# A change to a kernel

A Trainium2 kernel in raw Bass. Each change is traced through the code before it is run; then its result is given, and at the end why.

## The inputs

From the reference program:

~~~python
kernel_name = 'mk_adj_preln_d1_adj_128_a03a24'
_drawn_inputs = setup_inputs
def setup_inputs(seed: int = 0):
    np.random.seed(seed)
    _w = jnp.asarray
    def _rec_inputs():
        import jax
        import jax.numpy as jnp
        _gk = jax.random.key(seed)
        x = -0.000929 + 1 * jax.random.normal(jax.random.fold_in(_gk, 1), (8192, 128), jnp.float32)
        _a = jax.random.bernoulli(jax.random.fold_in(_gk, 2), 0.000976562, (8192, 8192))
        _a = jnp.logical_or(_a, jnp.eye(8192, dtype=bool))
        _af = _a.astype(jnp.float32)
        _af = _af * jax.random.uniform(jax.random.fold_in(_gk, 3), (8192, 8192), jnp.float32, 0.05, 1e+09)
        adj = _af
        return x, adj
    x, adj = _rec_inputs()
    def _L0_gnn_setup():
        import jax, jax.numpy as jnp
        import numpy as np
        N, F_IN, F_OUT, H = (8192, 128, 128, 4)
        NEG = -1000000000.0
        key = jax.random.key(seed)
        k1, k2, k3, k4, k5 = jax.random.split(key, 5)
        x = jax.random.normal(k1, (N, F_IN), dtype=jnp.float32)
        edge = jax.random.uniform(k2, (N, N)) < 0.05
        mask = jnp.where(edge, 0.0, NEG).astype(jnp.float32)
        def xavier(k, shape, fan_in, fan_out):
            lim = float(np.sqrt(6.0 / (fan_in + fan_out)))
            return jax.random.uniform(k, shape, minval=-lim, maxval=lim, dtype=jnp.float32)
        W = xavier(k3, (H, F_IN, F_OUT), F_IN, F_OUT)
        a_src = xavier(k4, (H, F_OUT), F_OUT, 1)
        a_tgt = xavier(k5, (H, F_OUT), F_OUT, 1)
        return {'x': x, 'mask': mask, 'W': W, 'a_src': a_src, 'a_tgt': a_tgt}
    _L0_gnn_all = _L0_gnn_setup()
    _L0_gnn_in = {k: v for k, v in _L0_gnn_all.items() if k in ('W', 'a_src', 'a_tgt', )}
    del _L0_gnn_all
    return {
        "x": x,
        "adj": adj,
        "L0_gnn_W": _L0_gnn_in["W"],
        "L0_gnn_a_src": _L0_gnn_in["a_src"],
        "L0_gnn_a_tgt": _L0_gnn_in["a_tgt"],
    }
def setup_inputs(seed=0):
    import zlib
    import numpy as np
    out = dict(_drawn_inputs(seed))
    spreads = {}
    factors = {}
    for name, (base, spread) in spreads.items():
        noise = np.random.default_rng([zlib.crc32(name.encode()), seed]).standard_normal(out[name].shape)
        drawn = base * np.exp(spread * noise) if base else spread * noise
        out[name] = jnp.asarray(drawn.astype(out[name].dtype))
    for name, factor in factors.items():
        out[name] = (out[name] * factor).astype(out[name].dtype)
    return out
~~~

## The kernel

This version passes the check below. Parts that the changes do not touch are left out, as marked.

~~~python
import math
from contextlib import ExitStack
import concourse.bass as bass
from concourse import mybir
P = 128
F32 = mybir.dt.float32
I32 = mybir.dt.int32
U32 = mybir.dt.uint32
ALU = mybir.AluOpType
ACT = mybir.ActivationFunctionType
AX = mybir.AxisListType
EPS = 1e-5
SLOPE = 0.2
KAPPA = 2.0 ** -5
GAP = 16.5 / KAPPA
UNDERFLOW = 105.0
ROUNDING = 2.0 ** -22
PART = 0.25
E_BIAS = -1.0 - 2.0 * math.log(2.0)
class Arena:
    def __init__(self, tensor, start=0):
        self.tensor, self.at = tensor, start
    def take(self, dims, dt=F32):
        words = 1
        for d in dims:
            words *= d
        assert self.at + words <= self.tensor.shape[1], (self.at, words)
        v = self.tensor[:, self.at:self.at + words]
        self.at += words
        if dt != F32:
            v = v.bitcast(dt)
        names = "abcd"[:len(dims)]
        if len(dims) > 1:
            v = v.rearrange("p (" + " ".join(names) + ") -> p " + " ".join(names),
                            **{n: d for n, d in zip(names, dims)})
        return v
def gat_kernel(nc, x, adj, W, a_src, a_tgt, out):
    N, F = x.shape
    H, _, O = W.shape
    NT = N // P
    CH = 8
    NC = NT // CH
    assert F == P and O == P and H * O == 512 and NT % (2 * CH) == 0
    with ExitStack() as ctx:
        def sb(name, shape, dt=F32):
            return ctx.enter_context(nc.sbuf_tensor(name, shape, dt))
        c = dict(N=N, F=F, H=H, O=O, NT=NT, CH=CH, NC=NC)
        c["w_sb"] = sb("w_sb", [P, H, O])
        c["wst"] = sb("wst", [P, 2 * H])
        c["ident"] = sb("ident", [P, P])
        c["ones"] = sb("ones", [P, P])
        c["mean"] = sb("mean", [P, NT])
        c["rstd"] = sb("rstd", [P, NT])
        c["nmr"] = sb("nmr", [P, NT])
        c["flag"] = sb("flag", [1, 1], I32)
        c["arena"] = sb("arena", [P, 52200])
        c["x_t"] = x.rearrange("(t p) f -> p t f", p=P)
        c["out_t"] = out.rearrange("(t p) f -> p t f", p=P)
        c["adj_t"] = adj.rearrange("(t p) j -> p t j", p=P)
        c["adj_r"] = adj.rearrange("(r p t) j -> r p t j", p=P, t=8)
        c["psum"] = [ctx.enter_context(nc.psum_tensor(f"ps{b}", [P, 1024], F32)) for b in range(4)]
        peaked_path(nc, ctx, c, W, a_src, a_tgt, dense_path(nc, ctx, c))
def peaked_path(nc, ctx, c, W, a_src, a_tgt, dense):
    N, F, H, O, NT = (c[k] for k in ("N", "F", "H", "O", "NT"))
    w_sb, wst, ident, ones, mean, rstd, nmr, flag = (
        c[k] for k in ("w_sb", "wst", "ident", "ones", "mean", "rstd", "nmr", "flag"))
    x_t, out_t, adj_r = (c[k] for k in ("x_t", "out_t", "adj_r"))
    NP = 4
    PT = NT // NP
    G = 8
    RT = NT // G
    RC = RT * P
    NQ = 3
    WIDE = NQ * P
    BODY = 3
    WIDTHS = [1] + [NQ] * 20 + [2, 1]
    STRIPS = len(WIDTHS)
    LOOP_END = BODY * 6
    RING = 12
    AHEAD = RING - G
    LEAD = 3
    FRONT = [(0, 0), (1, 0), (2, 0), (0, 1), (1, 1), (0, 2), (2, 1), (1, 2), (2, 2)]
    assert sum(WIDTHS) == NT and BODY * G % RING == 0
    assert all(n == NQ for n in WIDTHS[1:LOOP_END])
    F1 = F + 1
    LAST_SLOT = 8
    XT = NT // (RING - LAST_SLOT)
    QUAD = 4
    PAIRS = NT // 2
    def sem(name):
        return ctx.enter_context(nc.semaphore(name))
    sums = nc.dram_tensor("sums", [N + P, F], F32).ap()
    sums_t = sums.rearrange("(t p) f -> p t f", p=P)
    sums_rows = sums.rearrange("(p t) f -> p (t f)", p=P)
    ZERO = (N + P) // P * F // 13
    A = Arena(c["arena"])
    h = A.take([NT, F1])
    S0 = A.at
    ring = A.take([RING, RT * WIDE])
    acc = A.take([RT * WIDE])
    place = A.take([RC])
    range_at = A.take([G])
    dummy = A.take([1])
    first = A.take([1])
    cert = A.take([BODY, NQ, G + 1])
    hist = A.take([NT, G + 1])
    cmx = A.take([BODY, NQ])
    in_range = A.take([BODY, NQ])
    junk = A.take([NQ, G])
    base = A.take([NQ])
    found = A.take([NQ])
    idx = A.take([BODY, NQ])
    same = A.take([NQ, P])
    later = A.take([NQ])
    target = A.take([BODY, NQ], U32)
    rows = A.take([BODY, NQ, F1])
    zero = rows.rearrange("p i q f -> p (i q f)")[:, 0:ZERO]
    small = A.take([4])
    bad = A.take([4])
    tot = A.take([NT])
    wsq = A.take([2 * H])
    flag_f = A.take([1])
    half = A.take([NT])
    var = A.take([NT])
    e_bias = A.take([1])
    part = A.take([1])
    B = Arena(c["arena"], S0 + (RING - 1) * RT * WIDE)
    a_row = B.take([2, H, O])
    a_w = B.take([2, H, O])
    stats = B.take([NT, 6])
    assert B.at <= S0 + RING * RT * WIDE
    D = Arena(c["arena"], S0)
    agg = D.take([NT, F])
    osb = D.take([NT, O])
    w_part = D.take([H, O])
    stage = D.take([2, QUAD * P])
    m = D.take([4, 2, H, O])
    s1 = D.take([4, 2, O])
    assert D.at <= S0 + LAST_SLOT * RT * WIDE
    e, s2, x_rows = [], [], []
    for b in range(RING - LAST_SLOT):
        X = Arena(c["arena"], S0 + (LAST_SLOT + b) * RT * WIDE)
        if b < 2:
            e.append(X.take([2, H, O]))
        else:
            s2 += [X.take([2, 2, O]), X.take([2, 2, O])]
        x_rows.append(X.take([XT, O]))
        assert X.at <= S0 + (LAST_SLOT + b + 1) * RT * WIDE
    turned_ps = [c["psum"][b][:, :].rearrange("p (t i) -> p t i", i=P) for b in range(2)]
    cells_ps = c["psum"][2]
    idx_ps = c["psum"][3][:, 0:NQ * P].rearrange("p (q i) -> p q i", i=P)
    sum_ps = c["psum"][3][:, 512:512 + NQ * F1].rearrange("p (q f) -> p q f", f=F1)
    v_ps = [c["psum"][b][:, :].rearrange("p (t h o) -> p t h o", t=2, h=H) for b in range(3)]
    agg_ps = [c["psum"][3][:, b * QUAD * P:(b + 1) * QUAD * P] for b in range(2)]
    check_ps = c["psum"][3][:, 512:1024]
    a_ps = c["psum"][3][:, :].rearrange("p (k h o) -> p k h o", k=2, h=H)
    s_w = sem("weights_landed")
    s_a = sem("attention_rows_landed")
    s_spread = sem("attention_rows_spread")
    s_x = [sem(f"x{i}_landed") for i in range(NP)]
    s_ones = sem("ones_set")
    s_ident = sem("ident_set")
    s_zero = sem("zero_set")
    s_const = sem("constants_set")
    s_cleared = sem("sums_cleared")
    s_weight = sem("weights_of_columns")
    s_first = sem("least_weight_of_later")
# ... lines 168 to 201 left out
    t_fa = sem("tail_h_filled_by_scalar")
    t_fd = sem("tail_h_filled_by_vector")
    t_p = sem("tail_v")
    t_e = sem("tail_exp")
    t_m = sem("tail_elu")
    t_s2 = sem("tail_two_heads")
    t_s1 = sem("tail_head_sum")
    t_h2 = sem("tail_two_heads_of_last")
    t_h1 = sem("tail_head_sum_of_last")
    t_o = sem("tail_rows")
    t_out = sem("tail_stored")
    g_d = sem("check_vector")
    g_n = sem("check_norms")
    g_b = sem("check_turned")
    d_begin = sem("peaked_path_done")
    def number(g, i):
        return g * BODY + i
    def former_of(g, i):
        return (g, i - 1) if i else (g - 1, BODY - 1)
    def latter_of(g, i):
        return (g, i + 1) if i + 1 < BODY else (g + 1, 0)
    def known(g):
        return isinstance(g, int)
    def first_strip(g, i):
        return known(g) and number(g, i) == 0
    def last_strip(g, i):
        return known(g) and number(g, i) == STRIPS - 1
    def subs(g, i):
        return WIDTHS[number(g, i)] if known(g) else NQ
    def split(g, i):
        return subs(g, i) == NQ and (not known(g) or number(g, i) >= 2)
    def sets_to(g, i):
        return sum(WIDTHS[:number(g, i)]) if known(g) else number(g, i) * NQ - (NQ - WIDTHS[0])
    def strips_of(engine, body):
        for i in range(BODY):
            body(0, i)
        with engine.Fori(1, LOOP_END // BODY) as g:
            for i in range(BODY):
                body(g, i)
        for Q in range(LOOP_END, STRIPS):
            body(Q // BODY, Q % BODY)
    def slot(i, r):
        return (i * G + r) % RING
    def landed(g, i, r):
        return g * (16 * BODY * G // RING) + 16 * ((i * G + r) // RING + 1)
    def wait_landed(engine, g, i, r):
        if last_strip(g, i):
            engine.wait_ge(f_end[r], 16)
        else:
            engine.wait_ge(f_in[slot(i, r)], landed(g, i, r))
    def piece(g, i, r):
        nq = subs(g, i)
        if last_strip(g, i):
            return ring[:, slot(former_of(g, i)[1], r), RT * (WIDE - P):RT * WIDE].rearrange("p (t j) -> p t j", t=RT)
        return ring[:, slot(i, r), 0:RT * nq * P].rearrange("p (t j) -> p t j", t=RT)
    def acc_of(nq):
        return acc[:, 0:RT * nq * P].rearrange("p (t j) -> p t j", t=RT)
    def order(nq):
        if nq == 1:
            return [(r, 0) for r in range(G)]
        if nq == NQ:
            return FRONT + [(r, q) for r in range(LEAD, G) for q in range(nq)]
        return [(r, q) for q in range(nq) for r in range(LEAD)] + [(r, q) for r in range(LEAD, G) for q in range(nq)]
    def at(g, i, n):
        return sets_to(g, i) * G + n
    def turned_before(g, i, r):
        old = r - AHEAD if r >= AHEAD else r - AHEAD + G
        prior = former_of(g, i) if r >= AHEAD else former_of(*former_of(g, i))
        last = max(n for n, (rr, _) in enumerate(order(subs(*prior))) if rr == old)
        return at(*prior, last + 1)
    def flag_of(engine):
        return engine.value_load(flag[0:1, 0:1], min_val=0, max_val=1)
    def h_of(w):
        return h[:, 2 * w:2 * w + 2, 0:F].unsqueeze(2).to_broadcast([P, 2, H, O])
    def added_before(engine, g, i):
        if not known(g) or number(g, i) > 1:
            engine.wait_ge(f_added, sets_to(*former_of(g, i)) * 16)
    def index_at(g, i):
        if known(g) and number(g, i) in SOON:
            return SOON[number(g, i)]
        nq = subs(g, i)
        return IDX_AT[nq], SUM_AT[nq], COPY_AT[nq]
    IDX_AT = {1: 1, 2: 2, 3: 8}
    SUM_AT = {1: 2, 2: 4, 3: 13}
    COPY_AT = {1: 2, 2: 4, 3: 15}
    SOON = {STRIPS - 3: (6, 9, 10)}
    NEXT_AT = {STRIPS - 3: NQ * G - 1, STRIPS - 2: 13}
    CHECKS = 20
    WARM = 15
    OPENED = {2: 1, 0: 2, 1: 3}
    with nc.Block() as block:
        @block.sync
        def _(sp):
            def load_x():
                for i in range(NP):
                    sp.dma_start(h[:, i * PT:(i + 1) * PT, 0:F], x_t[:, i * PT:(i + 1) * PT, :]).then_inc(s_x[i], 16)
            def clear_sums():
                sp.wait_ge(s_zero, 1)
                sp.dma_start(sums_rows, zero.unsqueeze(1).to_broadcast([P, 13, ZERO])).then_inc(s_cleared, 16)
            def strip(g, i):
                nq, Q = subs(g, i), number(g, i)
                for r in range(G):
                    cols = bass.ds(sets_to(g, i) * P, nq * P)
                    if last_strip(g, i):
                        sp.dma_start(piece(g, i, r), adj_r[r, :, :, cols]).then_inc(f_end[r], 16)
                        continue
                    if not (known(g) and Q * G + r < RING):
                        sp.wait_ge(f_turn, turned_before(g, i, r))
                    elif slot(i, r) == RING - 1:
                        sp.wait_ge(s_set, 3)
                        sp.wait_ge(s_stat, 1)
                    sp.dma_start(piece(g, i, r), adj_r[r, :, :, cols]).then_inc(f_in[slot(i, r)], 16)
                if known(g) and Q == 0:
                    load_x()
                if known(g) and Q == 1:
                    clear_sums()
            strips_of(sp, strip)
            sp.wait_ge(f_added, NT * 16)
            sp.dma_start(agg[:, 0:QUAD, :], sums_t[:, 0:QUAD, :]).then_inc(t_agg[G], 16)
            sp.dma_start(agg[:, QUAD:RT, :], sums_t[:, QUAD:RT, :]).then_inc(t_agg[0], 16)
            for k in range(1, G):
                sp.dma_start(agg[:, k * RT:(k + 1) * RT, :], sums_t[:, k * RT:(k + 1) * RT, :]).then_inc(t_agg[k], 16)
                if k % 2 == 1:
                    sp.dma_start(x_rows[k // 2], x_t[:, k // 2 * XT:(k // 2 + 1) * XT, :]).then_inc(t_x[k // 2], 16)
            sp.wait_ge(g_d, CHECKS)
            go = flag_of(sp)
            stores = [(k * QUAD, (k + 1) * QUAD) for k in range(NT // QUAD - 1)] + [(NT - 4, NT - 2), (NT - 2, NT)]
            for t0, t1 in stores:
                sp.wait_ge(t_o, t1 // 2)
                sp.dma_start(out_t[:, t0:t1, :], osb[:, t0:t1, :]).then_inc(t_out, 16)
            with sp.If(go > 0):
                sp.wait_ge(t_out, 16 * len(stores))
                sp.sem_inc(d_begin, 1)
                dense["sync"](sp)
            sp.wait_ge(t_out, 16 * len(stores))
        @block.gpsimd
        def _(pool):
            pool.memset(zero, 0.0).then_inc(s_zero, 1)
            pool.memset(ones[:, :], 1.0).then_inc(s_ones, 1)
            pool.wait_ge(s_ones, 1)
            pool.affine_select(ident[:, :], ones[:, :], pattern=[[-1, P]], compare_op=ALU.is_equal,
                               fill=0.0, base=0, channel_multiplier=1).then_inc(s_ident, 1)
            pool.iota(place, [[1, RT], [RT, P]], 0, 0, allow_small_or_imprecise_dtypes=True)
            pool.iota(range_at, [[RC, G]], 0, 0, allow_small_or_imprecise_dtypes=True)
            pool.iota(first, [[0, 1]], -P // 2, 1, allow_small_or_imprecise_dtypes=True)
            pool.iota(dummy, [[0, 1]], N, 1, allow_small_or_imprecise_dtypes=True).then_inc(s_const, 1)
            pool.sem_inc(f_kept, BODY)
            pool.memset(part, PART)
            pool.memset(e_bias, E_BIAS).then_inc(s_const, 1)
            def former(g, i):
                nq, Q = subs(g, i), number(g, i)
                if not last_strip(g, i):
                    pool.wait_ge(f_exp, at(g, i, nq * G) + 2)
                    pool.tensor_copy(hist[:, bass.ds(sets_to(g, i), nq), :], cert[:, i, 0:nq, :]).then_inc(f_kept, 1)
                pool.wait_ge(f_rows, Q + 1)
                pool.wait_ge(f_target, Q + 1)
                for q in range(nq):
                    if not (first_strip(g, i) and q == 0):
                        pool.wait_ge(f_added, (sets_to(g, i) + q) * 16)
                    pool.sem_inc(w_pool, 1)
                    pool.indirect_dma_start(sums, bass.IndirectOffsetOnAxis(target[:, i, q:q + 1], 0), rows[:, i, q, 0:F],
                                            None, compute_op=ALU.add).then_inc(f_added, 16)
            def strip(g, i):
                if not first_strip(g, i):
                    former(*former_of(g, i))
            pool.wait_ge(s_cleared, 16)
            strips_of(pool, strip)
            former((STRIPS - 1) // BODY, (STRIPS - 1) % BODY)
            for w in range(PAIRS - 1):
                pool.wait_ge(t_m, w + 1)
                if w >= 4:
                    pool.wait_ge(t_s1, w - 3)
# ... lines 374 to 379 left out
        def _(pe):
            def turn_maxima(g, i, q):
                nq, s = subs(g, i), sets_to(g, i) + q
                pe.wait_ge(f_max, s + 1)
                if not (first_strip(g, i) and q == 0):
                    pe.wait_ge(f_up, s)
                for u in range(RT):
                    mm = pe.transpose(cells_ps[:, u * P:(u + 1) * P], acc_of(nq)[:, u, q * P:(q + 1) * P], ident[:, :])
                mm.then_inc(f_mt, 1)
            def turn_idx(g, i):
                pe.wait_ge(f_idx, number(g, i) + 1)
                for q in range(subs(g, i)):
                    mm = pe.transpose(idx_ps[:, q, :], idx[:, i, q:q + 1].to_broadcast([P, P]), ident[:, :])
                mm.then_inc(f_idt, 1)
            def sum_same(g, i):
                Q = number(g, i)
                pe.wait_ge(f_same, Q + 1)
                if first_strip(g, i):
                    pe.wait_ge(f_h, NT)
                else:
                    pe.wait_ge(f_rows, Q)
                for q in range(subs(g, i)):
                    mm = pe.matmul(sum_ps[:, q, :], same[:, q, :],
                                   h[:, bass.ds(sets_to(g, i) + q, 1), :].rearrange("p t f -> p (t f)"),
                                   start=True, stop=True)
                mm.then_inc(f_sum, 1)
            def turn_chunk(g, i, n):
                nq = subs(g, i)
                r, q = order(nq)[n]
                pe.wait_ge(f_exp, at(g, i, n) + 1)
                if q == 0:
                    wait_landed(pe, g, i, r)
                for m in range(RT):
                    mm = pe.transpose(turned_ps[n % 2][:, m, :], piece(g, i, r)[:, m, q * P:(q + 1) * P], ident[:, :])
                mm.then_inc(f_turn, 1)
            def strip(g, i):
                nq, Q = subs(g, i), number(g, i)
                if not known(g) or Q not in [S + 1 for S in NEXT_AT]:
                    turn_maxima(g, i, 0)
                for n in range(nq * G):
                    if n % LEAD == LEAD - 1 and n // LEAD + 1 < nq:
                        turn_maxima(g, i, n // LEAD + 1)
                    turn_chunk(g, i, n)
                    if not first_strip(g, i):
                        if n == index_at(g, i)[0]:
                            turn_idx(*former_of(g, i))
                        if n == index_at(g, i)[1]:
                            sum_same(*former_of(g, i))
                    if known(g) and Q in NEXT_AT and n == NEXT_AT[Q]:
                        turn_maxima(*latter_of(g, i), 0)
            def turn_sums(k):
                if k == 0:
                    pe.wait_ge(t_agg[G], 16)
                elif k == 1 or k * QUAD % RT == 0:
                    pe.wait_ge(t_agg[k * QUAD // RT], 16)
                if k >= 2:
                    pe.wait_ge(t_stage, k - 1)
                for u in range(QUAD):
                    mm = pe.transpose(agg_ps[k % 2][:, u * P:(u + 1) * P], agg[:, k * QUAD + u, :], ident[:, :])
                mm.then_inc(t_turn, 1)
            def project(w):
                k = w * 2 // QUAD
                pe.wait_ge(t_stage, k + 1)
                if w % 3 == 2:
                    pe.wait_ge(t_fd, w // 3 + 1)
                else:
                    pe.wait_ge(t_fa, w // 3 * 2 + w % 3 + 1)
                for i in range(2):
                    at = (w * 2 + i) % QUAD * P
                    mm = pe.matmul(v_ps[w % 3][:, i], stage[:, k % 2, at:at + P], w_part, start=False, stop=True,
                                   skip_group_check=True)
                mm.then_inc(t_p, 1)
            def open_banks(b):
                for i in range(2):
                    mm = pe.matmul(v_ps[b][:, i], ident[:, :], w_sb[:, :, :], start=True, stop=True)
                mm.then_inc(t_open, 1)
            pe.wait_ge(s_ones, 1)
            pe.wait_ge(s_a, 32)
            for k in range(2):
                mm = pe.matmul(a_ps[:, k], ones[0:1, :], a_row[0:1, k], start=True, stop=True)
            mm.then_inc(s_spread, 1)
            pe.wait_ge(s_ident, 1)
            strips_of(pe, strip)
            pe.wait_ge(f_up, NT)
            open_banks(2)
            turn_idx((STRIPS - 1) // BODY, (STRIPS - 1) % BODY)
            sum_same((STRIPS - 1) // BODY, (STRIPS - 1) % BODY)
            pe.wait_ge(f_exp, NT * G + 2)
            open_banks(0)
            open_banks(1)
            pe.wait_ge(f_rows, STRIPS)
            pe.wait_ge(g_d, 1)
            pe.matmul(check_ps[:, 0:2 * H], ones[:, :], wsq[:, :], start=True, stop=True).then_inc(g_n, 1)
            pe.wait_ge(g_d, CHECKS - 2)
            pe.transpose(check_ps[0:1, 0:P], bad[:, 0:1], ident[:, :]).then_inc(g_b, 1)
            pe.wait_ge(f_added, NT * 16)
            for n in range(WARM):
                pe.transpose(agg_ps[0][:, n % QUAD * P:(n % QUAD + 1) * P], ident[:, :], ident[:, :])
            turn_sums(0)
            pe.wait_ge(g_d, CHECKS)
            turn_sums(1)
            pe.wait_ge(t_part, 1)
            for k in range(NT // QUAD):
                for w in range(k * QUAD // 2, (k + 1) * QUAD // 2):
                    project(w)
                if k + 2 < NT // QUAD:
                    turn_sums(k + 2)
            go = flag_of(pe)
            with pe.If(go > 0):
                pe.wait_ge(d_begin, 1)
                dense["tensor"](pe)
        @block.scalar
        def _(act):
            def strip(g, i):
                nq, Q = subs(g, i), number(g, i)
                seen = set()
                for n, (r, q) in enumerate(order(nq)):
                    if q not in seen:
                        seen.add(q)
                        act.wait_ge(f_nb, sets_to(g, i) + q + 1)
                    act.wait_ge(f_turn, at(g, i, n) + 1)
                    act.activation(turned_ps[n % 2], turned_ps[n % 2], ACT.Exp, scale=KAPPA, bias=cert[:, i, q, G:G + 1],
                                   accum_out=cert[:, i, q, r:r + 1]).then_inc(f_exp, 1)
                    if not first_strip(g, i) and n == index_at(g, i)[2]:
                        copy_sum(*former_of(g, i))
                if first_strip(g, i):
                    layer_norm()
            def layer_norm():
                act.wait_ge(s_stat, 3)
                act.activation(half[:, :], var[:, :], ACT.Sqrt).then_inc(s_sqrt, 1)
                act.wait_ge(s_stat, 5)
                with act.Fori(0, NT) as t:
                    tile = h[:, bass.ds(t, 1), 0:F].rearrange("p t f -> p (t f)")
                    act.activation(tile, tile, ACT.Relu, scale=rstd[:, bass.ds(t, 1)],
                                   bias=nmr[:, bass.ds(t, 1)]).then_inc(f_h, 1)
            def copy_sum(g, i):
                nq = subs(g, i)
                act.wait_ge(f_sum, number(g, i) + 1)
                added_before(act, g, i)
                act.copy(rows[:, i, 0:nq, :], sum_ps[:, 0:nq, :]).then_inc(f_rows, 1)
            def stage_sums(k):
                act.wait_ge(t_turn, k + 1)
                if k >= 2:
                    act.wait_ge(t_p, (k - 1) * QUAD // 2)
                act.copy(stage[:, k % 2, :], agg_ps[k % 2]).then_inc(t_stage, 1)
            def fill(w):
                act.wait_ge(t_open, OPENED[w % 3])
                if w >= 3:
                    act.wait_ge(t_m, w - 2)
                act.activation(v_ps[w % 3], h_of(w), ACT.Relu, scale=PART, bias=part).then_inc(t_fa, 1)
            act.dma_start(a_row[0:1, 0], a_src.rearrange("(k h) o -> k h o", k=1)).then_inc(s_a, 16)
            act.dma_start(a_row[0:1, 1], a_tgt.rearrange("(k h) o -> k h o", k=1)).then_inc(s_a, 16)
            act.dma_start(w_sb[:, :, :], W.rearrange("h f o -> f h o")).then_inc(s_w, 16)
            act.sem_inc(f_exp, 2)
            act.wait_ge(s_const, 1)
            act.activation(h[:, :, F], first.to_broadcast([P, NT]), ACT.Exp, scale=-1.0).then_inc(s_weight, 1)
            strips_of(act, strip)
            copy_sum((STRIPS - 1) // BODY, (STRIPS - 1) % BODY)
            act.wait_ge(f_turn, NT * G)
            act.wait_ge(s_const, 2)
            act.activation(w_part, w_sb[:, :, :], ACT.Copy, scale=PART).then_inc(t_part, 1)
            fill(0)
            fill(1)
            stage_sums(0)
            stage_sums(1)
            for w in range(PAIRS):
                act.wait_ge(t_p, w + 1)
                if w >= 2:
                    act.wait_ge(t_m, w - 1)
                act.activation(e[w % 2], v_ps[w % 3], ACT.Exp, scale=1.0 / PART, bias=e_bias).then_inc(t_e, 1)
                k = w * 2 // QUAD + 2
                if (w + 2) % 3 != 2 and 3 <= w + 2 < PAIRS:
                    fill(w + 2)
                if w % 2 == 1 and k < NT // QUAD:
                    stage_sums(k)
            act.wait_ge(g_d, CHECKS)
            go = flag_of(act)
            with act.If(go > 0):
                act.wait_ge(d_begin, 1)
                dense["scalar"](act)
        @block.vector
        def _(dve):
            def piece_max(g, i, r):
                nq, Q = subs(g, i), number(g, i)
                if r == 1:
                    cols = slice(P if split(g, i) else 0, nq * P)
                    wait_landed(dve, g, i, 0)
                    wait_landed(dve, g, i, 1)
                    dve.tensor_tensor(acc_of(nq)[:, :, cols], piece(g, i, 0)[:, :, cols], piece(g, i, 1)[:, :, cols],
                                      ALU.max).then_inc(f_acc, 1)
                else:
                    wait_landed(dve, g, i, r)
                    if r == 2 and split(g, i):
                        dve.wait_ge(f_acc0, Q - 1)
                    dve.wait_ge(f_acc, Q * (G - 2) + r - 1)
                    dve.tensor_tensor(acc_of(nq), acc_of(nq), piece(g, i, r), ALU.max).then_inc(f_acc, 1)
            def first_set_max(g, i):
                nq = subs(g, i)
                wait_landed(dve, g, i, 0)
                wait_landed(dve, g, i, 1)
                dve.tensor_tensor(acc_of(nq)[:, :, 0:P], piece(g, i, 0)[:, :, 0:P], piece(g, i, 1)[:, :, 0:P],
                                  ALU.max).then_inc(f_acc0, 1)
            def last_max(g, i, q):
                nq, Q = subs(g, i), number(g, i)
                cols = slice(q * P, (q + 1) * P)
                if q == 0:
                    wait_landed(dve, g, i, G - 1)
                    dve.wait_ge(f_acc, (Q + 1) * (G - 2))
                dve.tensor_tensor(acc_of(nq)[:, :, cols], acc_of(nq)[:, :, cols], piece(g, i, G - 1)[:, :, cols],
                                  ALU.max).then_inc(f_max, 1)
            def column_max(g, i, q):
                Q = number(g, i)
                s = sets_to(g, i) + q
                dve.wait_ge(f_mt, s + 1)
                dve.tensor_reduce(cmx[:, i, q:q + 1], cells_ps[:, :], AX.X, ALU.max).then_inc(f_mx, 1)
                if q == 0:
                    dve.wait_ge(f_kept, Q + 1)
                dve.wait_ge(f_mx, s + 1)
                dve.tensor_scalar(cert[:, i, q, G:G + 1], cmx[:, i, q:q + 1], -KAPPA, None, ALU.mult).then_inc(f_nb, 1)
                dve.scalar_tensor_tensor(cells_ps[:, :], cells_ps[:, :], cmx[:, i, q:q + 1], place,
                                         ALU.is_equal, ALU.mult, accum_out=in_range[:, i, q:q + 1]).then_inc(f_up, 1)
            def find_rows(g, i):
                nq, Q = subs(g, i), number(g, i)
                dve.wait_ge(f_exp, at(g, i, nq * G) + 2)
                dve.scalar_tensor_tensor(junk[:, 0:nq, :], cert[:, i, 0:nq, 0:G], 0.5,
                                         range_at.unsqueeze(1).to_broadcast([P, nq, G]),
                                         ALU.is_ge, ALU.mult).then_inc(f_hit, 1)
                dve.wait_ge(f_hit, Q + 1)
                dve.tensor_reduce(base[:, 0:nq], junk[:, 0:nq, :], AX.X, ALU.add).then_inc(f_base, 1)
                dve.wait_ge(f_base, Q + 1)
                dve.wait_ge(f_up, sets_to(g, i) + nq)
                dve.tensor_tensor(found[:, 0:nq], base[:, 0:nq], in_range[:, i, 0:nq], ALU.add).then_inc(f_found, 1)
                dve.wait_ge(f_found, Q + 1)
                dve.tensor_scalar(idx[:, i, 0:nq], found[:, 0:nq], N - 1.0, None, ALU.min).then_inc(f_idx, 1)
            def find_same(g, i):
                nq, Q = subs(g, i), number(g, i)
                dve.wait_ge(f_idt, Q + 1)
                if not first_strip(g, i):
                    dve.wait_ge(f_sum, Q)
                dve.tensor_tensor(same[:, 0:nq, :], idx_ps[:, 0:nq, :],
                                  idx[:, i, 0:nq].unsqueeze(2).to_broadcast([P, nq, P]), ALU.is_equal).then_inc(f_same, 1)
            def find_target(g, i):
                nq, Q = subs(g, i), number(g, i)
                dve.wait_ge(f_rows, Q + 1)
                dve.tensor_scalar(later[:, 0:nq], rows[:, i, 0:nq, F], first, dummy, ALU.is_ge, ALU.mult).then_inc(f_later, 1)
                added_before(dve, g, i)
                dve.wait_ge(f_later, Q + 1)
                dve.tensor_tensor(target[:, i, 0:nq], later[:, 0:nq], idx[:, i, 0:nq], ALU.max).then_inc(f_target, 1)
            def layer_norm():
                for i in range(NP):
                    dve.wait_ge(s_x[i], 16)
                    for t in range(i * PT, (i + 1) * PT):
                        ins = dve.bn_stats(stats[:, t, :], h[:, t, 0:F])
                ins.then_inc(s_set, 1)
                dve.wait_ge(s_set, 1)
                me, qe, mo, qo = (stats[:, :, i] for i in (1, 2, 4, 5))
                dve.tensor_tensor(mean[:, :], me, mo, ALU.add)
                dve.tensor_tensor(half, me, mo, ALU.subtract)
                dve.tensor_tensor(var, qe, qo, ALU.add).then_inc(s_stat, 1)
                dve.wait_ge(s_stat, 1)
                dve.tensor_scalar(mean[:, :], mean[:, :], 0.5, None, ALU.mult)
                dve.tensor_scalar(var, var, 1.0 / F, EPS, ALU.mult, ALU.add)
                dve.scalar_tensor_tensor(half, half, 0.25, half, ALU.mult, ALU.mult).then_inc(s_stat, 1)
                dve.wait_ge(s_stat, 2)
                dve.tensor_tensor(var, var, half, ALU.add).then_inc(s_stat, 1)
                dve.wait_ge(s_const, 1)
                dve.wait_ge(s_weight, 1)
                dve.tensor_scalar(first, h[:, 0, F:F1], 2.5, None, ALU.mult).then_inc(s_first, 1)
                dve.wait_ge(s_w, 16)
                dve.wait_ge(s_spread, 1)
                for k in range(2):
                    ins = dve.tensor_tensor(a_w[:, k], w_sb[:, :, :], a_ps[:, k], ALU.mult)
                ins.then_inc(s_set, 1)
                dve.wait_ge(s_set, 2)
                dve.tensor_reduce(wst[:, :].rearrange("p (k h) -> p k h", k=2), a_w, AX.X, ALU.add).then_inc(s_set, 1)
                dve.wait_ge(s_set, 3)
                dve.tensor_tensor(wsq, wst[:, :], wst[:, :], ALU.mult).then_inc(g_d, 1)
                dve.wait_ge(s_sqrt, 1)
                dve.reciprocal(rstd[:, :], half).then_inc(s_stat, 1)
                dve.wait_ge(s_stat, 4)
                dve.scalar_tensor_tensor(nmr[:, :], mean[:, :], -1.0, rstd[:, :], ALU.mult, ALU.mult).then_inc(s_stat, 1)
                dve.wait_ge(s_first, 1)
            def strip(g, i):
                nq = subs(g, i)
                after, before = latter_of(g, i), former_of(g, i)
                last_max(g, i, 0)
                for q in range(nq):
                    if q + 1 < nq:
                        last_max(g, i, q + 1)
                    if q == nq - 1 and not first_strip(g, i) and not last_strip(g, i):
                        find_rows(*before)
                    if q == nq - 1 and not last_strip(g, i) and split(*after):
                        first_set_max(*after)
                    column_max(g, i, q)
                    if last_strip(g, i):
                        find_rows(*before)
                if first_strip(g, i):
                    layer_norm()
                soon = known(g) and number(g, i) in SOON
                if not last_strip(g, i) and nq == NQ or first_strip(g, i):
                    piece_max(*after, 1)
                    if not soon:
                        piece_max(*after, 2)
                if not first_strip(g, i):
                    find_same(*before)
                if not last_strip(g, i) and nq < NQ and not first_strip(g, i):
                    piece_max(*after, 1)
                    piece_max(*after, 2)
                if soon:
                    piece_max(*after, 2)
                if soon or nq == 2:
                    find_target(*before)
                if not last_strip(g, i):
                    piece_max(*after, 3)
                    piece_max(*after, 4)
                    piece_max(*after, 5)
                if not first_strip(g, i) and not soon and nq != 2:
                    find_target(*before)
                if not last_strip(g, i):
                    piece_max(*after, 6)
            def fill(w):
                dve.wait_ge(t_open, OPENED[w % 3])
                if w >= 3:
                    dve.wait_ge(t_m, w - 2)
                dve.tensor_scalar(v_ps[w % 3], h_of(w), PART, PART, ALU.mult, ALU.add).then_inc(t_fd, 1)
            def elu(w):
                dve.wait_ge(t_e, w + 1)
                if w >= 4:
                    dve.wait_ge(t_s2, w - 3)
                dve.scalar_tensor_tensor(m[:, w % 4], e[w % 2], PART, v_ps[w % 3],
                                         ALU.min, ALU.max).then_inc(t_m, 1)
            def last_heads():
                w = PAIRS - 1
                dve.wait_ge(t_m, w + 1)
                dve.wait_ge(t_s1, w - 3)
                dve.tensor_tensor(s2[w % 4], m[:, w % 4, :, 0:2, :], m[:, w % 4, :, 2:4, :], ALU.add).then_inc(t_h2, 1)
                dve.wait_ge(t_h2, 1)
                dve.wait_ge(t_o, w - 3)
                dve.tensor_tensor(s1[:, w % 4], s2[w % 4][:, :, 0, :], s2[w % 4][:, :, 1, :], ALU.add).then_inc(t_h1, 1)
            def finish(w):
                tiles = slice(2 * w, 2 * w + 2)
                if w < PAIRS - 1:
                    dve.wait_ge(t_s1, w + 1)
                else:
                    dve.wait_ge(t_h1, 1)
                dve.wait_ge(t_x[2 * w // XT], 16)
                dve.scalar_tensor_tensor(osb[:, tiles, :], s1[:, w % 4], -1.0, x_rows[2 * w // XT][:, 2 * w % XT:2 * w % XT + 2, :],
                                         ALU.add, ALU.add).then_inc(t_o, 1)
            dve.wait_ge(s_const, 1)
            for r in range(1, G - 1):
                piece_max(0, 0, r)
            strips_of(dve, strip)
            find_rows((STRIPS - 1) // BODY, (STRIPS - 1) % BODY)
            dve.tensor_copy(hist[:, NT - 1:NT, :], cert[:, (STRIPS - 1) % BODY, 0:1, :]).then_inc(f_kept, 1)
            find_same((STRIPS - 1) // BODY, (STRIPS - 1) % BODY)
            find_target((STRIPS - 1) // BODY, (STRIPS - 1) % BODY)
            dve.wait_ge(f_kept, STRIPS + BODY)
            lim, neg, nrm = small[:, 0:1], small[:, 1:2], small[:, 2:3]
            count = [1]
            def done(ins):
                ins.then_inc(g_d, 1)
                count[0] += 1
                dve.wait_ge(g_d, count[0])
            done(dve.tensor_reduce(tot, hist[:, :, 0:G], AX.X, ALU.add))
            done(dve.tensor_scalar(tot, tot, 1.0, None, ALU.not_equal))
            done(dve.tensor_scalar(half, nmr[:, :], 0.0, 0.0, ALU.mult, ALU.not_equal))
            done(dve.tensor_tensor(tot, tot, half, ALU.max))
            done(dve.tensor_reduce(bad[:, 1:2], tot, AX.X, ALU.max))
            done(dve.tensor_reduce(lim, hist[:, :, G], AX.X, ALU.max))
            done(dve.tensor_reduce(neg, hist[:, :, G], AX.X, ALU.min))
            done(dve.tensor_scalar(neg, neg, -1.0, None, ALU.mult))
            done(dve.tensor_tensor(lim, lim, neg, ALU.max))
            done(dve.tensor_scalar(lim, lim, -ROUNDING / KAPPA, GAP - UNDERFLOW, ALU.mult, ALU.add))
            done(dve.tensor_scalar(lim, lim, 0.0, None, ALU.max))
            done(dve.tensor_tensor(lim, lim, lim, ALU.mult))
            dve.wait_ge(g_n, 1)
            done(dve.tensor_reduce(nrm, check_ps[:, 0:2 * H], AX.X, ALU.max))
            done(dve.tensor_scalar(nrm, nrm, 4.0 * F * 1.02, None, ALU.mult))
            done(dve.tensor_tensor(nrm, nrm, lim, ALU.is_lt))
            done(dve.tensor_scalar(bad[:, 2:3], nrm, -1.0, 1.0, ALU.mult, ALU.add))
            done(dve.tensor_tensor(bad[:, 0:1], bad[:, 1:2], bad[:, 2:3], ALU.max))
            dve.wait_ge(g_b, 1)
            done(dve.tensor_reduce(flag_f[0:1, 0:1], check_ps[0:1, 0:P], AX.X, ALU.max))
            done(dve.tensor_copy(flag[:, :], flag_f[0:1, 0:1]))
            assert count[0] == CHECKS
            go = flag_of(dve)
            fill(2)
            for w in range(PAIRS + 4):
                if w < PAIRS:
                    elu(w)
                if w % 3 == 2 and w + 3 < PAIRS:
                    fill(w + 3)
                if w >= 4:
                    finish(w - 4)
                if w == PAIRS:
                    last_heads()
# ... lines 776 to 778 left out
def dense_path(nc, ctx, c):
    N, H, O, NT, CH, NC = (c[k] for k in ("N", "H", "O", "NT", "CH", "NC"))
    w_sb, wst, ident, rstd, nmr, x_t, out_t, adj_t = (
        c[k] for k in ("w_sb", "wst", "ident", "rstd", "nmr", "x_t", "out_t", "adj_t"))
    def sem(name):
        return ctx.enter_context(nc.semaphore(name))
    A = Arena(c["arena"])
# ... lines 786 to 835 left out
    COMB = 4
    FINAL = 4
# ... lines 838 to 858 left out
    def dense_tensor(pe):
        def turn_h(k):
            pe.wait_ge(d_hc, k + 1)
            pe.transpose(pH, hc, ident[:, :]).then_inc(d_hps, 1)
            pe.wait_ge(d_hT, k + 1)
        def spread_src():
            for hd in range(H):
                mm = pe.matmul(pW[:, hd, :], w_bc[:, hd, :], hT, start=True, stop=True, skip_group_check=True)
            return mm
        def turn_adj(n, b, cycle):
            pe.wait_ge(d_nat[b], (cycle + 1) * 16)
            pe.wait_ge(d_z, n + 1)
            for c in range(CH):
                mm = pe.transpose(pT[b][:, c, :], nat[b][:, c * P:(c + 1) * P], ident[:, :])
            mm.then_inc(d_turn, 1)
# ... lines 874 to 887 left out
        with pe.Fori(0, NT) as t:
# ... lines 889 to 891 left out
            for gg in range(NC // 2):
                for b in range(2):
# ... lines 894 to 897 left out
                    for c in range(CH):
                        for hd in range(H):
                            mm = pe.matmul(pO[:, hd, :], z[:, hd, c, :], proj[:, g * CH + c, hd, :],
                                           start=(g == 0 and c == 0 and hd == 0), stop=(g == NC - 1 and c == CH - 1),
                                           skip_group_check=True)
                    mm.then_inc(d_zfree, 1)
    def dense_scalar(act):
        def copy_h(k, t):
            act.copy(hc, h[:, t, :]).then_inc(d_hc, 1)
            act.wait_ge(d_hps, k + 1)
            act.copy(hT, pH).then_inc(d_hT, 1)
            act.wait_ge(d_small, k + 1)
# ... lines 910 to 937 left out
        def scores(n, src, tgt, T):
            dve.wait_ge(d_zfree, n + 1)
            dve.tensor_tensor(z[:, :, :, :], src, tgt, ALU.add).then_inc(d_u, 1)
            dve.wait_ge(d_u, n + 1)
            dve.scalar_tensor_tensor(z[:, :, :, :], z[:, :, :, :], SLOPE, z[:, :, :, :],
                                     ALU.mult, ALU.max).then_inc(d_l, 1)
            dve.wait_ge(d_l, n + 1)
            dve.wait_ge(d_turn, n + 3)
            dve.tensor_tensor(z[:, :, :, :], z[:, :, :, :],
                              T[:, :, :].rearrange("p (g c) i -> p g c i", g=1).to_broadcast([P, H, CH, P]),
                              ALU.add).then_inc(d_z, 1)
            dve.wait_ge(d_z, n + 3)
# ... lines 950 to 1021 left out
_INS = ["x", "adj", "L0_gnn_W", "L0_gnn_a_src", "L0_gnn_a_tgt"]
def kernel(**inputs):
# ... lines 1024 to 1028 left out
    for name in _INS:
        a = np.ascontiguousarray(inputs[name])
        arrays[f"in_{name}"] = a
        args.append(nc.dram_tensor(f"in_{name}", a.shape, mybir.dt.from_np(a.dtype), kind="ExternalInput").ap())
    shape = inputs["x"].shape
    args.append(nc.dram_tensor("out", shape, F32, kind="ExternalOutput").ap())
# ... lines 1035 to 1038 left out
~~~

## The check

Each version is built for the chip and then run in the instruction-level simulator with its race detector on. The run must end, and the outputs must be finite and agree with the reference within bounds. A version can fail by a data race, a semaphore race, a deadlock, NaN or inf, wrong values, a read of memory that it has not written, or a refusal by the build. The simulator fills memory that was never written with NaN and refuses most reads of bytes that still belong to an earlier tile.

## Change 1, to the kernel above

~~~diff
--- before.py
+++ after.py
@@ -73,7 +73,7 @@
     NQ = 3
     WIDE = NQ * P
     BODY = 3
-    WIDTHS = [1] + [NQ] * 20 + [2, 1]
+    WIDTHS = [2] + [NQ] * 19 + [2, 2, 1]
     STRIPS = len(WIDTHS)
     LOOP_END = BODY * 6
     RING = 12
@@ -284,8 +284,8 @@
     IDX_AT = {1: 1, 2: 2, 3: 8}
     SUM_AT = {1: 2, 2: 4, 3: 13}
     COPY_AT = {1: 2, 2: 4, 3: 15}
-    SOON = {STRIPS - 3: (6, 9, 10)}
-    NEXT_AT = {STRIPS - 3: NQ * G - 1, STRIPS - 2: 13}
+    SOON = {STRIPS - 4: (6, 9, 10)}
+    NEXT_AT = {STRIPS - 2: 13}
     CHECKS = 20
     WARM = 15
     OPENED = {2: 1, 0: 2, 1: 3}
~~~

### Trace

1. The diff, hunk by hunk.
- `WIDTHS = [2] + [NQ] * 19 + [2, 2, 1]`: changes `subs`, `sets_to`, `order` and `piece` for strips 0, 20 and 21, the offsets of nearly every strip, and all semaphore counts built from `sets_to`.
- `SOON = {STRIPS - 4: (6, 9, 10)}`: moves the early schedule from strip 20 to strip 19.
- `NEXT_AT = {STRIPS - 2: 13}`: drops the early `turn_maxima` in strip 20 for strip 21.

2. Counts. The sum is 2 + 57 + 2 + 2 + 1 = 64 = NT, and STRIPS is 1 + 19 + 3 = 23 as before. LOOP_END is 18 and `WIDTHS[1:18]` is all 3, so both asserts hold. For symbolic g, `sets_to` is 3Q - (3 - 2) = 3Q - 1. Strip 3 by sum is 2 + 3 + 3 = 8 and by formula 8, so they agree.

3. Does the ring still recycle safely after strip 0? Strip 1 has r = 0..3 in slots 8..11 and r = 4..7 in slots 0..3, where it waits for strip 0's rows 0..3. `order(2)` is (0,0),(1,0),(2,0),(0,1),(1,1),(2,1),(3,0),(3,1),.... Row 0 is last at n = 3, so `turned_before` gives 4. Chunk 3 waits `f_exp` 4; with the initial 2, exps 0 and 1 are done, and these waited `f_nb` 1. DVE's maxima over row 0 had been collected by the `f_acc` waits before that. This closes by `pe.wait_ge(f_exp, at(g, i, n) + 1)`.

4. Does PE stall in strip 0? `turn_maxima(0,0,0)` runs first; at n = 2, `turn_maxima` for q = 1 needs `f_max` 2 and `f_up` 1. DVE issues last_max 0, last_max 1, then column_max 0, which gives both. No cycle.

5. The tail. Strip 21 (i = 0) uses slots 0..7, words 0 to 8*256; strip 22 uses the same slots from 8*256 to 8*384, so they are disjoint. SP waits for the prior occupants when it issues strip 21. `NEXT_AT` leaves strip 20 without an entry, and PE strip 21 is not in `[S + 1 for S in NEXT_AT]` = [22], so it turns its own q = 0 maxima. Strip 20 takes `index_at` (2, 4, 4): find_rows(19) precedes column_max(1) on DVE and needs only strip 19's exps, so it closes too.

6. Width 2 is also tested directly in the DVE `strip`: `if soon or nq == 2: find_target(*before)`. Does strip 0 now enter it? `nq = subs(0, 0)` = 2, and this line has no `first_strip` guard, unlike `find_same` just above (`if not first_strip(g, i)`). With the old width 1 it was not entered. `before = former_of(0, 0)` = (-1, 2), so Q = -1, and `WIDTHS[-1]` gives nq = 1.

7. That call by hand. `dve.wait_ge(f_rows, Q + 1)` is a wait for 0, which holds nothing. The first instruction reads `rows[:, 2, 0:1, F]`. Its word in `rows` is 2*3*129 + 128 = 902. The only early writer is the `zero` memset; ZERO is 65*128 // 13 = 640, so it covers words 0..639. ACT's `copy_sum` writes `rows[:, 2]` only for strip 2, which comes after DVE has passed strip 0. `rows` lies after the ring and `acc`, outside the overlays B, D and X. Word 902 is therefore unwritten and holds NaN.

8. The second instruction, `target[:, 2, 0:1]` from `later` and `idx[:, 2, 0:1]`, also reads an `idx` that nothing has written: its first writer is `find_rows` of strip 2. Its wait `f_later` >= 0 does not hold it behind the write of `later`, and the Trainium skill's Vector page says that the drain does not make a same-engine read-after-write safe. That is a second, later fault, a race.

9. The extra `f_later` and `f_target` increments put every following count one ahead. For strip 0 the Pool wait `f_target` >= 1 can be met by the spurious increment, so the scatter may read `target[:, 0]` too early. This too is later.

10. Ranking. The ring, tail and PE schedules hold. The unguarded `find_target` in strip 0 runs on every schedule, and its first operand was never written; the unordered `later` read and the shifted counts follow it. The forecast is a read of unwritten memory, with a reported data race on `later` or NaN as the nearest alternatives.

Verdict before the run: it reads memory that it has not written, or goes out of bounds (chance of passing: 3 in 100).

### Result

The version read memory that it had not written, or went out of bounds.

~~~text
RuntimeError: Attempt to read data for sbuf tensor arena (id: 14) accessed memory that's uninitialized
~~~

## Trying a fix

Steps 6 and 7 found it: the uninitialized `arena` (id: 14) access is the `rows[:, 2, 0:1, F]` read, word 902 of `rows`. The repair must keep strip 0 out of `find_target`; a guard there also removes the extra increments of steps 8 and 9.

~~~diff
--- before.py
+++ after.py
@@ -688,5 +688,5 @@
                 if soon:
                     piece_max(*after, 2)
-                if soon or nq == 2:
+                if soon or nq == 2 and not first_strip(g, i):
                     find_target(*before)
                 if not last_strip(g, i):
~~~

With the guard, strip 0 calls no `find_target`, and strips 1 to 22 still call it once each for their predecessor, so `f_later` and `f_target` match Q + 1 again. The patch adds no wait and takes no space. The remaining risk is a fault hidden so far in the new tail, where strips 19 to 21 use the moved schedule; its waits close when followed by hand, so a pass is likely. Chance of passing: 88 in 100.

The patched version passed the check.

The run confirms that the guard alone cures the fault: the check reports no other fault in the patched version. It adds no wait and gives up nothing of the change, since strips 1 to 22 keep their calls and the new widths, `SOON` and `NEXT_AT` stay. The printed vector `strip` shows no other unguarded call on the former strip. The run does not separate the faults of steps 8 and 9, and the patched version was not run on a chip.

## Why change 1 failed

The rule comes from the message: memory must be written before a vector instruction reads it. Before change 1, strip 0 had width 1, which kept `nq == 2` false and so stood in for the missing guard. By the code a chip is exposed too, not run: the extra `f_target` increment lets Pool's `pool.wait_ge(f_target, Q + 1)` pass before strip 0's targets exist, so its scatter may use wrong rows.

The trace in hindsight. Steps 6 and 7 decided it: the missing guard, then the unwritten word beyond the cleared ones, which recounts correctly. Step 7 is false in "`copy_sum` writes `rows[:, 2]` only for strip 2": every strip with i = 2 writes it, 2, 5, 8 and so on to 20; strip 2 is the first, so the finding stands. Step 1 is false in naming strip 21: its width is 2 and its offset 61 before and after the change, and only strips 0 and 20 change width; nothing in the verdict rests on it. The second faults, in steps 8 and 9, are absent from the patched version, since the guard removes that call. The first result does not reach the tail in step 5, but the patched version keeps that schedule and passed the check.

To carry over. When a change gives the first strip a width that a schedule condition tests, evaluate each such condition for the first strip and check that every call on the former strip is guarded there; index -1 into a Python list such as `WIDTHS` raises no error when the kernel is built, and waits for 0 hold nothing back.
